# A change to a kernel

A Trainium2 kernel in raw Bass for eight cores. Each change is traced through the code before it is run; then its result is given, and at the end why.

## The inputs

From the reference program:

~~~python
kernel_name = 'mk_prb_d1_jaxref_1024_2764e6'
~~~

The reference program's inputs, by name, type and shape, before any split over the cores:

~~~text
L0_attn_x: float32 [8, 4096, 1024]
L0_attn_W_in: float32 [4192, 1024]
L0_attn_W_dt: float32 [2048, 64]
L0_attn_b_dt: float32 [2048]
L0_attn_A_log: float32 [2048, 16]
L0_attn_D: float32 [2048]
L0_attn_conv_w: float32 [2048, 1, 4]
L0_attn_conv_b: float32 [2048]
L0_attn_W_out: float32 [1024, 2048]
L0_attn_ln_g: float32 [1024]
L0_attn_ln_b: float32 [1024]
L0_ffn_CB: float32 [1024, 1024]
L0_ffn_SCB: float32 [1024]
L0_ffn_bias: float32 [1024]
~~~

## The kernel

This version passes the check below. Parts that the changes do not touch are left out, as marked.

~~~python
import math
import numpy as np
from contextlib import ExitStack
import concourse.bass as bass
import concourse.mybir as mybir
from concourse.bass_utils import run_bass_kernel_spmd
F32 = mybir.dt.float32
F32R = mybir.dt.float32r
BF16 = mybir.dt.bfloat16
AF = mybir.ActivationFunctionType
ALU = mybir.AluOpType
L, D, DI, NS, RK = 4096, 1024, 2048, 16, 64
NJ = DI // 128
NK = D // 128
T = 1024
NW = L // T
NTB = T // 128
NSTEP = NW * NJ
NG = NSTEP * NS
NB = NG // 4
EPS = 1e-5
def build_nc():
# ... lines 23 to 28 left out
    Wx = din("Wx", [NJ, 128, NK * 128])
    Wz = din("Wz", [NJ, 128, NK * 128])
    Wpre_in = din("Wpre_in", [128, NK * 96])
    Wdt_in = din("Wdt_in", [RK, DI])
    WoU = din("WoU", [6, 128, 8 * 512])
# ... lines 34 to 39 left out
    lnrow = din("lnrow", [4, D])
    out = nc.dram_tensor("out", [L, D], F32, kind="ExternalOutput").ap()
    h_WoU = dscr("h_WoU", [6, 128, 8 * 512], BF16)
    h_xnT = dscr("h_xnT", [128, NK, L], BF16)
    h_C = dscr("h_C", [NW, NS, T], BF16)
    h_yg = dscr("h_yg", [128, NJ, L], BF16)
    stk = ExitStack()
    ent = stk.enter_context
    with stk:
        def sem(name):
            return ent(nc.semaphore(name))
        def sb(name, shape, dtype):
# ... lines 52 to 71 stand in the diff
        qO = [sem("qOa"), sem("qOb"), sem("qOc")]
        qWT = sem("qWT")
        A_neg = sb("A_neg", [128, NJ * NS], F32)
# ... lines 75 to 81 stand in the diff
        identb = sb("identb", [128, 128], BF16)
        cns = sb("cns", [128, 4], F32)
        lng = sb("lng", [128, D], F32)
        lnb = sb("lnb", [128, D], F32)
# ... lines 86 to 97 stand in the diff
        st1 = sb("st1", [128, NW * NTB, 4], F32)
        dtp = [sb("dtp_a", [RK, T], BF16), sb("dtp_b", [RK, T], BF16)]
        Cev = sb("Cev", [80, 128], BF16)
        Btn = [sb("Btn_a", [128, NTB, NS], BF16), sb("Btn_b", [128, NTB, NS], BF16)]
        BD = sb("BD", [128, NS, NTB, 128], BF16)
        xs = sb("xs", [128, T + 4], F32R)
# ... lines 104 to 120 stand in the diff
        rr = sb("rr", [128, D], F32)
        ff = sb("ff", [128, D], F32)
        st2 = sb("st2", [128, 8], F32)
        pXt = [ent(nc.psum_tensor("pX_a", [128, T], F32)), ent(nc.psum_tensor("pX_b", [128, T], F32))]
        pYt = ent(nc.psum_tensor("pY_t", [128, T], F32))
        pM = ent(nc.psum_tensor("pM_t", [128, T], F32))
        M0, M1 = pM[:, 0:512], pM[:, 512:1024]
# ... lines 128 to 133 left out
        def o_step(s):
            return s - NJ if NJ <= s < NSTEP else None
        def ln2_step(s):
            q = o_step(s - 1)
            return q // 2 if q is not None and q % 2 == 1 else None
        NOQ = (NW - 1) * NJ
# ... lines 140 to 149 stand in the diff
            else:
                eng.wait_ge(qX1[2], 16 * (i - NTB + 1))
        def T_wait(eng, i):
            if i < NTB:
                eng.wait_ge(qT[i % 2], 16 * (i // 2 + 1))
            else:
                eng.wait_ge(qT[0], 16 * (NTB // 2 + i - NTB + 1))
# ... lines 157 to 162 left out
        def x2_wait(eng, i):
            if i < NOT:
                eng.wait_ge(qX2[0], 16 * (i + 1))
            else:
                k = i - NOT
                eng.wait_ge(qX2[k % 2], 16 * ((NOT if k % 2 == 0 else 0) + k // 2 + 1))
# ... lines 169 to 177 left out
        def _(sync):
            sync.dma_start(out=identf[:], in_=ident).then_inc(qC, 16)
            sync.dma_start(out=A_neg[:], in_=A_logr).then_inc(qC, 16)
            sync.dma_start(out=convw[:], in_=convw_c).then_inc(qC, 16)
            sync.dma_start(out=convb[:], in_=convb_c).then_inc(qC, 16)
            sync.dma_start(out=bdt[:], in_=bdt_c).then_inc(qC, 16)
# ... lines 184 to 191 stand in the diff
                if i + 2 < NTB:
                    sync.dma_start(out=xin_of(i)[:], in_=x[tok(i + 2), :]).then_inc(qX1[i % 2], 16)
                T_wait(sync, i)
# ... lines 195 to 211 stand in the diff
                else:
                    sync.wait_ge(qWS, 16 * 6)
                src = h_WoU[u % 6].rearrange("p (k o) -> p k o", o=512)
                sync.dma_start(out=wo[u % 2][:], in_=src).then_inc(qWO[u % 2], 16)
            for s in range(-1, NSTEP):
# ... lines 217 to 225 stand in the diff
                    if i > NTB:
                        sync.wait_ge(pLN, i)
                        sync.wait_ge(qXS[1], 16 * (i - NTB))
# ... lines 229 to 252 stand in the diff
                q = o_step(s)
                if q is not None:
                    wo_load(3 * q + 2)
# ... lines 256 to 261 stand in the diff
            sync.wait_ge(pX, NG)
            for u in range(4):
                sync.dma_start(out=wo_tail(u), in_=h_WoU[u].rearrange("p (k o) -> p k o", o=512)).then_inc(qWT, 16)
            for k in range(NTB):
                i = NOT + k
                sync.wait_ge(vO, k + 1)
                sync.dma_start(out=out[tok(i), :], in_=out_tail[k % 2][:]).then_inc(qO[k % 2], 16)
            sync.wait_ge(qO[2], 16 * NOT)
# ... lines 270 to 272 left out
        def _(tensor):
            tensor.wait_ge(qCW, 32)
            tensor.wait_ge(vC, 1)
            def ln_small(i):
                src = xnT[:, :, tok(i)] if i < NTB else xnTt[:]
# ... lines 278 to 289 left out
            def do_X(g):
# ... lines 291 to 294 left out
                if s % NJ == 0:
                    if w == 0:
                        tensor.wait_ge(vBD, n + 1)
                    else:
                        tensor.wait_ge(gBD, (w - 1) * NS + n + 1)
                if g >= 2:
                    tensor.wait_ge(vS, g - 1)
                for tb in range(NTB):
                    ins = tensor.matmul(pXt[g % 2][:, tok(tb)], dtuT[s % 2][:, tb, :], BD[:, n, tb, :], start=True, stop=True)
                ins.then_inc(pX, 1)
            def do_y(b):
                s, q = divmod(b, 4)
# ... lines 307 to 316 stand in the diff
                        hs = slice(h * 512, (h + 1) * 512)
                        ins = tensor.matmul(pYt[:, hs], identb[:], hb[b % 2][:, k, hs], start=False, stop=(q == 3 and k == 3))
                ins.then_inc(pY, 1)
            for s in range(-1, NSTEP):
                w, j = divmod(s, NJ)
                p = s + 1
                pw, pj = divmod(p, NJ)
                q = o_step(s)
                more = p < NSTEP
# ... lines 326 to 336 stand in the diff
                                tensor.wait_ge(aOY, o_step(s - 1) + 1)
                            elif s >= 0:
# ... lines 339 to 347 stand in the diff
                        tensor.wait_ge(gK, p + 1)
                        tensor.wait_ge(aXS, p + 1)
                        for h in range(2):
                            for k in range(4):
                                ins = tensor.matmul((M0, M1)[h], kdiag[:, k, :], xs[:, h * 512 + k:h * 512 + k + 512], start=(k == 0), stop=(k == 3))
                        ins.then_inc(pCV, 1)
                    if more and n == 6:
                        tensor.wait_ge(aU, p + 1)
                        if pj == 0:
                            tensor.wait_ge(aSM, NTB * (pw + 1))
                        for h in range(2):
                            ins = tensor.matmul((M0, M1)[h], Wdt[:, tok(pj)], dtp[pw % 2][:, h * 512:(h + 1) * 512], start=True, stop=True)
# ... lines 360 to 393 stand in the diff
            tensor.wait_ge(aOY, NOQ)
            tensor.wait_ge(aOF, NOQ)
            tensor.wait_ge(vS, NG)
            for k in range(NTB):
                i = NOT + k
                po, pf = pO_tail[k % 2]
# ... lines 400 to 402 left out
                for h in range(2):
                    hs = slice(h * 512, (h + 1) * 512)
                    for jj in range(NJ):
                        ins = tensor.matmul(po[:, hs], ygt_tail[k % 2][:, jj, :], wo_tail(3 * h + jj // 8)[:, jj % 8, :], start=(jj == 0), stop=(jj == 15))
                ins.then_inc(pT, 1)
                if k >= 2:
                    tensor.wait_ge(vT2, k - 1)
                for h in range(2):
                    hs = slice(h * 512, (h + 1) * 512)
                    for kk in range(NK):
                        ins = tensor.matmul(pf[:, hs], xnT[:, kk, tok(k)], wo_tail(3 * h + 2)[:, kk, :], start=(kk == 0), stop=(kk == 7))
# ... lines 414 to 423 stand in the diff
            def rstd(dst, src, mid, eps, done, k):
                scalar.activation(out=mid, in_=src, func=AF.Ln, scale=cns[:, 0:1], bias=eps).then_inc(done, 1)
                scalar.wait_ge(done, 2 * k + 1)
                scalar.activation(out=dst, in_=mid, func=AF.Exp, scale=-0.5).then_inc(done, 1)
            def rstd1(i):
                scalar.activation(out=st[:, 4:5], in_=st[:, 3:4], func=AF.Ln, scale=cns[:, 0:1], bias=cns[:, 1:2]).then_inc(aRS, 1)
                scalar.wait_ge(aRS, 2 * i + 1)
# ... lines 431 to 433 left out
            def ln_small(i):
# ... lines 435 to 437 left out
                scalar.copy(out=dtp[wb][:, tok(i % NTB)], in_=ps[0:RK, 0:128])
                if i >= 1:
                    scalar.wait_ge(qCS, 16 * i)
                scalar.copy(out=Cev[64:80, :], in_=ps[64:80, 0:128])
                scalar.copy(out=Btn[wb][:, i % NTB, :], in_=ps[:, 128:144]).then_inc(aSM, 1)
            for i in range(NTB):
# ... lines 444 to 450 stand in the diff
                    ln_small(i - 1)
# ... lines 452 to 457 stand in the diff
                pw, pj = divmod(p, NJ)
                more = p < NSTEP
                qp = o_step(s - 1)
                t1 = ln1_step(s)
                ts = lnsmall_step(s)
                t2 = ln2_step(s)
                for n in range(NS):
# ... lines 465 to 539 stand in the diff
                scalar.wait_ge(vR, k + 1)
                stats(out_tail[k % 2][:], st2, nst).then_inc(aS2, 1)
                nst += 1
                scalar.wait_ge(vT2, k + 1)
                rstd(st2[:, 5:6], st2[:, 3:4], st2[:, 4:5], cns[:, 1:2], aR2, NOT + k)
        @block.vector
        def _(vector):
            vector.memset(cns[:, 0:1], 1.0 / D)
            vector.memset(cns[:, 1:2], EPS)
# ... lines 549 to 560 stand in the diff
            vector.tensor_scalar(out=A_neg[:], in0=A_neg[:], scalar1=-1.0, scalar2=None, op0=ALU.mult).then_inc(vC, 1)
            tiny = 0
            for i in range(NTB):
                vector.wait_ge(aST, i + 1)
                vector.tensor_scalar(out=st[:, 2:3], in0=st[:, 0:1], scalar1=-1.0 / D, scalar2=None, op0=ALU.mult).then_inc(vK, 1)
                tiny += 1
# ... lines 567 to 579 left out
            def scan(g):
                s, n = divmod(g, NS)
                w, j = divmod(s, NJ)
                b = g // 4
                vector.wait_ge(pX, g + 1)
                vector.wait_ge(aE, g + 1)
                if n % 4 == 0:
                    if b >= 2:
                        vector.wait_ge(pY, b - 1)
# ... lines 589 to 595 stand in the diff
                w, j = divmod(s, NJ)
                vector.wait_ge(vS, 4 * b + 4)
                if w + 1 < NW:
# ... lines 599 to 613 stand in the diff
                po, pf = pO_tail[k % 2]
                xr, rt = xres_tail[k % 2], out_tail[k % 2]
                if k >= 2:
                    vector.wait_ge(qO[k % 2], 16 * (k // 2))
                elif k == 0:
                    vector.wait_ge(qO[2], 16 * NOT)
# ... lines 620 to 643 left out
                vector.scalar_tensor_tensor(out=rt[:], in0=rt[:], scalar=st2[:, 5:6], in1=ff[:],
                                            op0=ALU.mult, op1=ALU.add).then_inc(vK, 1)
                small += 1
                vector.wait_ge(vK, small)
                vector.wait_ge(gXB, k + 1)
                vector.tensor_tensor(out=rt[:], in0=rt[:], in1=xr[:], op=ALU.add).then_inc(vO, 1)
        @block.gpsimd
        def _(gpsimd):
# ... lines 652 to 672 stand in the diff
                p = s + 1
# ... lines 674 to 752 stand in the diff
                    gpsimd.dma_start(out=out[tok(t2), :], in_=rr[:]).then_inc(qO[2], 16)
                if t1 is not None:
                    gpsimd.wait_ge(aRS, 2 * t1 + 2)
                    gpsimd.wait_ge(gTI, t1 - NTB + 1)
                    T_wait(gpsimd, t1 - 1)
                    gpsimd.tensor_copy(out=st1[:, t1, 1:2], in_=st[:, 2:3])
                    gpsimd.tensor_scalar(out=xn[:], in0=xin[:], scalar1=st[:, 2:3], scalar2=st1[:, t1, 0:1],
                                         op0=ALU.add, op1=ALU.mult).then_inc(gXN, 1)
                if q is not None and q % 2 == 0:
                    i = q // 2
                    if i >= 1:
                        gpsimd.wait_ge(gO, i)
                    gpsimd.dma_start(out=xres[:], in_=x[tok(i), :]).then_inc(qX2[0], 16)
                nx = ln1_step(s + 1)
                if nx is not None:
# ... lines 768 to 782 stand in the diff
                i = NOT + k
                if k >= 2:
                    gpsimd.wait_ge(pT, 2 * k - 3)
                gpsimd.dma_start(out=ygt_tail[k % 2], in_=h_yg[:, :, tok(i)]).then_inc(qYT[k % 2], 16)
                if k == 0:
                    gpsimd.wait_ge(gO, NOT)
# ... lines 789 to 809 left out
        hs = slice(h * 512, (h + 1) * 512)
# ... lines 811 to 842 left out
~~~

## The check

Each version is built for the chip and then run in the instruction-level simulator with its race detector on. The run must end, and the outputs must be finite and agree with the reference within bounds. A version can fail by a data race, a semaphore race, a deadlock, NaN or inf, wrong values, a read of memory that it has not written, or a refusal by the build. The simulator fills memory that was never written with NaN and refuses most reads of bytes that still belong to an earlier tile.

## Change 1, to the kernel above

~~~diff
--- before.py
+++ after.py
@@ -52,20 +52,19 @@
             return ent(nc.sbuf_tensor(name, shape, dtype))
         pX, pY, pXS, pCV, pDT, pLN, pZ, pOU, pT = [sem(n) for n in (
             "pX", "pY", "pXS", "pCV", "pDT", "pLN", "pZ", "pOU", "pT")]
-        aC, aE, aXS, aU, aDT, aZ, aYS, aOY, aOF, aST, aRS, aSM, aS2, aR2, aSQ, aV = [sem(n) for n in (
-            "aC", "aE", "aXS", "aU", "aDT", "aZ", "aYS", "aOY", "aOF", "aST", "aRS", "aSM", "aS2", "aR2", "aSQ", "aV")]
+        aC, aE, aXS, aU, aDT, aZ, aYS, aOY, aOF, aST, aRS, aSM, aS2, aR2, aSQ, aV, aFR = [sem(n) for n in (
+            "aC", "aE", "aXS", "aU", "aDT", "aZ", "aYS", "aOY", "aOF", "aST", "aRS", "aSM", "aS2", "aR2", "aSQ", "aV", "aFR")]
         vC, vS, vK, vH, vTI, vXN, vBD, vR, vT2, vO = [sem(n) for n in (
             "vC", "vS", "vK", "vH", "vTI", "vXN", "vBD", "vR", "vT2", "vO")]
-        gK, gHU, gDT, gDTU, gYG, gBD, gTI, gXN, gR, gT2, gO, gSEQ, gXB = [sem(n) for n in (
-            "gK", "gHU", "gDT", "gDTU", "gYG", "gBD", "gTI", "gXN", "gR", "gT2", "gO", "gSEQ", "gXB")]
-        qC, qCW, qWS, qXW, qCS, qXL = [sem(n) for n in ("qC", "qCW", "qWS", "qXW", "qCS", "qXL")]
+        gK, gHU, gDT, gDTU, gYG, gBD, gTI, gXN, gR, gT2, gO, gSEQ, gXB, gFF, gLN, gDD = [sem(n) for n in (
+            "gK", "gHU", "gDT", "gDTU", "gYG", "gBD", "gTI", "gXN", "gR", "gT2", "gO", "gSEQ", "gXB", "gFF", "gLN", "gDD")]
+        qC, qCW, qWS, qXW, qCS, qXL, qLN, qWx, qWz, qYS = [sem(n) for n in (
+            "qC", "qCW", "qWS", "qXW", "qCS", "qXL", "qLN", "qWx", "qWz", "qYS")]
         qX1 = [sem("qX1a"), sem("qX1b"), sem("qX1c")]
         qT = [sem("qTa"), sem("qTb")]
         qXS = [sem("qXSa"), sem("qXSb")]
-        qW = [sem("qWa"), sem("qWb")]
-        qCB = [sem("qCBa"), sem("qCBb")]
+        qCB = [sem("qCBa"), sem("qCBb"), sem("qCBc"), sem("qCBd")]
         qDT = [sem("qDTa"), sem("qDTb")]
-        qYS = [sem("qYSa"), sem("qYSb")]
         qWO = [sem("qWOa"), sem("qWOb")]
         qYT = [sem("qYTa"), sem("qYTb")]
         qX2 = [sem("qX2a"), sem("qX2b")]
@@ -75,7 +74,6 @@
         convw = sb("convw", [128, NJ * 4], F32)
         convb = sb("convb", [128, NJ], F32)
         bdt = sb("bdt", [128, NJ], F32)
-        bdt60 = sb("bdt60", [128, NJ], F32)
         Dcol = sb("Dcol", [128, NJ], F32)
         Dhl = sb("Dhl", [128, NJ, 2], BF16)
         identf = sb("identf", [128, 128], F32)
@@ -86,12 +84,11 @@
         scb = sb("scb", [128, D], F32)
         Wpre = sb("Wpre", [128, NK, 96], BF16)
         Wdt = sb("Wdt", [RK, DI], BF16)
-        wx = [sb("wx_a", [128, NK, 128], BF16), sb("wx_b", [128, NK, 128], BF16)]
-        wz = [sb("wz_a", [128, NK, 128], BF16), sb("wz_b", [128, NK, 128], BF16)]
+        wx = sb("wx", [128, NK, 128], BF16)
+        wz = sb("wz", [128, NK, 128], BF16)
         wo = [sb("wo_a", [128, 8, 512], BF16), sb("wo_b", [128, 8, 512], BF16)]
         xin = sb("xin", [128, D], F32)
         xn = sb("xn", [128, D], BF16)
-        junk = sb("junk", [128, D], BF16)
         xnT = sb("xnT", [128, NK, T], BF16)
         xnTt = sb("xnTt", [128, NK, 128], BF16)
         st = sb("st", [128, 8], F32)
@@ -104,17 +101,16 @@
         hist = sb("hist", [128, NJ, 4], F32R)
         kdiag = sb("kdiag", [128, 4, 128], F32R)
         ddiag = [sb("ddiag_a", [128, 2, 128], BF16), sb("ddiag_b", [128, 2, 128], BF16)]
-        ut = [sb("ut_a", [128, T], BF16), sb("ut_b", [128, T], BF16)]
+        ut = sb("ut", [128, T], BF16)
         dt = [sb("dt_a", [128, T], BF16), sb("dt_b", [128, T], BF16)]
         dtu = sb("dtu", [128, T], BF16)
         dtuT = [sb("dtuT_a", [128, NTB, 128], BF16), sb("dtuT_b", [128, NTB, 128], BF16)]
         sz = [sb("sz_a", [128, T], BF16), sb("sz_b", [128, T], BF16)]
-        dA = [sb("dA_" + c, [128, T], F32) for c in "abcd"]
+        dA = [sb("dA_" + c, [128, T], F32) for c in "abc"]
         hb = [sb("hb_a", [128, 4, T], BF16), sb("hb_b", [128, 4, T], BF16)]
         carry = sb("carry", [128, NJ * NS], BF16)
-        Cbc = [sb("Cbc_a", [128, 4, T], BF16), sb("Cbc_b", [128, 4, T], BF16)]
+        Cbc = sb("Cbc", [128, NS, T], BF16)
         ysb = sb("ysb", [128, T], F32)
-        yg = [sb("yg_a", [128, T], BF16), sb("yg_b", [128, T], BF16)]
         ygt = sb("ygt", [128, NJ, 128], BF16)
         xnt = sb("xnt", [128, NK, 128], BF16)
         xres = sb("xres", [128, D], F32)
@@ -140,10 +136,12 @@
         NOT = NOQ // 2
         def tok(i):
             return slice(i * 128, (i + 1) * 128)
+        def h_C_of(i):
+            return h_C[i // NTB][:, tok(i % NTB)]
         def xin_of(i):
             return (xin, xres)[i % 2] if i < NTB else xin
         def xn_of(i):
-            return (xn, yg[0])[i % 2] if i < NTB else xn
+            return (xn, sz[0])[i % 2] if i < NTB else xn
         def x1_wait(eng, i):
             if i < NTB:
                 eng.wait_ge(qX1[i % 2], 16 * (i // 2 + 1))
@@ -184,8 +182,6 @@
             sync.dma_start(out=Dcol[:], in_=D_c).then_inc(qC, 16)
             for i in range(2):
                 sync.dma_start(out=xin_of(i)[:], in_=x[tok(i), :]).then_inc(qX1[i % 2], 16)
-            for r, dst in enumerate((lng, lnb, scb, ff)):
-                sync.dma_start(out=dst[:], in_=lnrow[r:r + 1, :].to_broadcast([128, D])).then_inc(qC, 16)
             for i in range(NTB):
                 sync.wait_ge(vXN, i + 1)
                 sync.dma_start_transpose(out=xnT[:, :, tok(i)], in_=xn_of(i)[:]).then_inc(qT[i % 2], 16)
@@ -195,17 +191,16 @@
                 sync.dma_start(out=h_xnT[:, :, tok(i)], in_=xnT[:, :, tok(i)]).then_inc(qXS[0], 16)
                 if i >= 1:
                     sync.wait_ge(aSM, i)
-                    sync.dma_start(out=h_C[(i - 1) // NTB][:, tok((i - 1) % NTB)], in_=Cev[64:80, :]).then_inc(qCS, 16)
+                    sync.dma_start(out=h_C_of(i - 1), in_=Cev[64:80, :]).then_inc(qCS, 16)
             sync.wait_ge(aSM, NTB)
-            sync.dma_start(out=h_C[0][:, tok(NTB - 1)], in_=Cev[64:80, :]).then_inc(qCS, 16)
-            def cbc_load(b):
-                w, q = b // (4 * NJ), b % 4
-                if b % (4 * NJ) == 0:
+            sync.dma_start(out=h_C_of(NTB - 1), in_=Cev[64:80, :]).then_inc(qCS, 16)
+            def cbc_load(w, q):
+                if q == 0:
                     sync.wait_ge(qCS, 16 * NTB * (w + 1))
-                if b >= 2:
-                    sync.wait_ge(vH, b - 1)
+                if w >= 1:
+                    sync.wait_ge(vH, 4 * (NJ * w - 1) + q + 1)
                 src = h_C[w][4 * q:4 * q + 4, :].unsqueeze(0).to_broadcast([128, 4, T])
-                sync.dma_start(out=Cbc[b % 2][:], in_=src).then_inc(qCB[b % 2], 16)
+                sync.dma_start(out=Cbc[:, 4 * q:4 * q + 4, :], in_=src).then_inc(qCB[q], 16)
             def wo_load(u):
                 if u >= 2:
                     sync.wait_ge(pOU, u - 1)
@@ -217,9 +212,10 @@
                 w, j = divmod(s, NJ)
                 p = s + 1
                 if s == -1:
-                    cbc_load(0)
-                if s >= 0:
-                    cbc_load(4 * s + 1)
+                    for q in range(4):
+                        cbc_load(0, q)
+                if s >= 1 and j == 0:
+                    cbc_load(w, 3)
                 i = ln1_step(s - 1)
                 if i is not None:
                     sync.wait_ge(gXN, i - NTB + 1)
@@ -229,24 +225,17 @@
                     sync.dma_start_transpose(out=xnTt[:], in_=xn[:]).then_inc(qT[0], 16)
                     T_wait(sync, i)
                     sync.dma_start(out=h_xnT[:, :, tok(i)], in_=xnTt[:]).then_inc(qXS[1], 16)
-                if s >= 0:
-                    cbc_load(4 * s + 2)
+                if j == NJ - 1 and 0 <= s and w + 1 < NW:
+                    cbc_load(w + 1, 0)
+                    cbc_load(w + 1, 1)
+                if i is not None:
+                    sync.wait_ge(aSM, i + 1)
+                    sync.dma_start(out=h_C_of(i), in_=Cev[64:80, :]).then_inc(qCS, 16)
                 if p < NSTEP:
                     sync.wait_ge(gDTU, p + 1)
                     if p >= 2:
                         sync.wait_ge(pX, 16 * (p - 1))
                     sync.dma_start_transpose(out=dtuT[p % 2][:], in_=dtu[:]).then_inc(qDT[p % 2], 16)
-                if s >= 0:
-                    cbc_load(4 * s + 3)
-                if i is not None:
-                    sync.wait_ge(aSM, i + 1)
-                    sync.dma_start(out=h_C[i // NTB][:, tok(i % NTB)], in_=Cev[64:80, :]).then_inc(qCS, 16)
-                if j == NJ - 2 and 0 <= s and w + 1 < NW:
-                    sync.wait_ge(pZ, p + 1)
-                    sync.wait_ge(qXS[1], 16 * NTB * (w + 1))
-                    sync.dma_start(out=xnT[:], in_=h_xnT[:, :, (w + 1) * T:(w + 2) * T]).then_inc(qXW, 16)
-                if 0 <= s and 4 * s + 4 < NB:
-                    cbc_load(4 * s + 4)
                 if s == NJ - 1:
                     wo_load(0)
                     wo_load(1)
@@ -256,6 +245,12 @@
                     if q + 1 < NOQ:
                         wo_load(3 * q + 3)
                         wo_load(3 * q + 4)
+                if j == NJ - 1 and 0 <= s and w + 1 < NW:
+                    cbc_load(w + 1, 2)
+                if j == NJ - 2 and 0 <= s and w + 1 < NW:
+                    sync.wait_ge(pZ, p + 1)
+                    sync.wait_ge(qXS[1], 16 * NTB * (w + 1))
+                    sync.dma_start(out=xnT[:], in_=h_xnT[:, :, (w + 1) * T:(w + 2) * T]).then_inc(qXW, 16)
             for u in (4, 5):
                 sync.wait_ge(pOU, 3 * NOQ)
                 sync.dma_start(out=wo_tail(u), in_=h_WoU[u].rearrange("p (k o) -> p k o", o=512)).then_inc(qWT, 16)
@@ -307,10 +302,11 @@
                 if q == 0:
                     if s >= 1:
                         tensor.wait_ge(aYS, s)
+                    tensor.wait_ge(gDD, s + 1)
                     for h in range(2):
                         hs = slice(h * 512, (h + 1) * 512)
                         for r in range(2):
-                            tensor.matmul(pYt[:, hs], ddiag[s % 2][:, r, :], ut[s % 2][:, hs], start=(r == 0), stop=False)
+                            tensor.matmul(pYt[:, hs], ddiag[s % 2][:, r, :], ut[:, hs], start=(r == 0), stop=False)
                 tensor.wait_ge(vH, b + 1)
                 for k in range(4):
                     for h in range(2):
@@ -326,11 +322,9 @@
                 for n in range(NS):
                     if 0 <= 16 * s + n + 1 < NG:
                         do_X(16 * s + n + 1)
-                    if s >= 0 and n % 4 == 1 and 4 * s + n // 4 >= 1:
-                        do_y(4 * s + n // 4 - 1)
                     if more and n in (0, 1, 2):
                         if n == 0:
-                            tensor.wait_ge(qW[p % 2], 32 * (p // 2 + 1))
+                            tensor.wait_ge(qWx, 16 * (p + 1))
                             if pw >= 1 and pj == 0:
                                 tensor.wait_ge(qXW, 16 * pw)
                             if o_step(s - 1) is not None:
@@ -339,9 +333,9 @@
                                 tensor.wait_ge(aZ, p)
                         if n == 1 and o_step(s - 1) is not None:
                             tensor.wait_ge(aOF, o_step(s - 1) + 1)
+                        h = 0 if n == 0 else 1
                         for k in range(*((0, 8), (0, 4), (4, 8))[n]):
-                            h = 0 if n == 0 else 1
-                            ins = tensor.matmul((M0, M1)[h], wx[p % 2][:, k, :], xnT[:, k, h * 512:(h + 1) * 512], start=(k == 0), stop=(k == NK - 1))
+                            ins = tensor.matmul((M0, M1)[h], wx[:, k, :], xnT[:, k, h * 512:(h + 1) * 512], start=(k == 0), stop=(k == NK - 1))
                         if n == 2:
                             ins.then_inc(pXS, 1)
                     if more and n == 4:
@@ -360,34 +354,38 @@
                         ins.then_inc(pDT, 1)
                     i = lnsmall_step(s)
                     if n == 7 and i is not None:
-                        tensor.wait_ge(aDT, p + 1)
+                        if more:
+                            tensor.wait_ge(aFR, p + 1)
                         ln_small(i)
                     if more and n in (8, 9, 10):
                         if n == 8:
-                            tensor.wait_ge(aDT, p + 1)
+                            tensor.wait_ge(qWz, 16 * (p + 1))
+                            tensor.wait_ge(aFR, p + 1)
                             if i is not None:
                                 tensor.wait_ge(aSM, i + 1)
                         h = 0 if n == 8 else 1
                         for k in range(*{8: (0, 8), 9: (0, 4), 10: (4, 8)}[n]):
-                            ins = tensor.matmul((M0, M1)[h], wz[p % 2][:, k, :], xnT[:, k, h * 512:(h + 1) * 512], start=(k == 0), stop=(k == NK - 1))
+                            ins = tensor.matmul((M0, M1)[h], wz[:, k, :], xnT[:, k, h * 512:(h + 1) * 512], start=(k == 0), stop=(k == NK - 1))
                         if n == 10:
                             ins.then_inc(pZ, 1)
-                    if q is not None and n in (12, 13, 14, 15):
-                        if n == 12:
+                    if q is not None and n in (11, 12, 13, 14):
+                        if n == 11:
                             if more:
                                 tensor.wait_ge(aZ, p + 1)
                             yt_wait(tensor, q // 2)
                             tensor.wait_ge(qXL, 16 * (q // 2 + 1))
-                        u = 3 * q + {12: 0, 13: 1, 14: 1, 15: 2}[n]
+                        u = 3 * q + {11: 0, 12: 1, 13: 2, 14: 2}[n]
                         tensor.wait_ge(qWO[u % 2], 16 * (u // 2 + 1))
-                        for k in range(*{12: (0, 8), 13: (0, 4), 14: (4, 8), 15: (0, 8)}[n]):
-                            if n == 15:
+                        for k in range(*{11: (0, 8), 12: (0, 8), 13: (0, 4), 14: (4, 8)}[n]):
+                            if n >= 13:
                                 ins = tensor.matmul(M1, xnt[:, k, :], wo[u % 2][:, k, :], start=(k == 0), stop=(k == 7))
                             else:
                                 jj = k + 8 * (u % 3)
                                 ins = tensor.matmul(M0, ygt[:, jj, :], wo[u % 2][:, k, :], start=(jj == 0), stop=(jj == 15))
                         if n != 13:
                             ins.then_inc(pOU, 1)
+                    if s >= 0 and n % 4 == 1 and 4 * s + n // 4 >= 1:
+                        do_y(4 * s + n // 4 - 1)
             do_y(NB - 1)
             tensor.wait_ge(qWT, 16 * 6)
             tensor.wait_ge(aYS, NSTEP)
@@ -414,10 +412,10 @@
                 ins.then_inc(pT, 1)
         @block.scalar
         def _(scalar):
-            scalar.wait_ge(qC, 16 * 10)
+            scalar.wait_ge(qC, 16 * 6)
             scalar.wait_ge(vC, 1)
             scalar.activation(out=A_neg[:], in_=A_neg[:], func=AF.Exp).then_inc(aC, 1)
-            def stats(src, dst, k):
+            def stats(src, dst, k, junk=xn):
                 scalar.activation(out=junk[:], in_=src, func=AF.Square, accum_out=dst[:, 1:2]).then_inc(aSQ, 1)
                 scalar.wait_ge(aSQ, k + 1)
                 return scalar.activation(out=junk[:], in_=src, func=AF.Identity, accum_out=dst[:, 0:1])
@@ -444,7 +442,9 @@
                 x1_wait(scalar, i)
                 if i >= 1:
                     scalar.wait_ge(vXN, i)
-                stats(xin_of(i)[:], st, i).then_inc(aST, 1)
+                if i >= 2:
+                    T_wait(scalar, i - 2)
+                stats(xin_of(i)[:], st, i, xn_of(i)).then_inc(aST, 1)
                 scalar.wait_ge(vTI, i + 1)
                 rstd1(i)
                 if i >= 1:
@@ -452,6 +452,7 @@
             ln_small(NTB - 1)
             scalar.wait_ge(vC, 2)
             nst = NTB
+            last_T = NTB - 2
             for s in range(-1, NSTEP + 1):
                 w, j = divmod(s, NJ)
                 p = s + 1
@@ -465,75 +466,74 @@
                     g = 16 * s + n
                     if 0 <= g < NG:
                         if n == 0:
-                            scalar.wait_ge(gDT, 2 * s + 2)
-                        if g >= 4:
-                            scalar.wait_ge(vS, g - 3)
-                        scalar.activation(out=dA[g % 4][:], in_=dt[s % 2][:], func=AF.Exp,
+                            scalar.wait_ge(gDT, s + 1)
+                        if g >= 3:
+                            scalar.wait_ge(vS, g - 2)
+                        scalar.activation(out=dA[g % 3][:], in_=dt[s % 2][:], func=AF.Exp,
                                           scale=A_neg[:, j * NS + n:j * NS + n + 1]).then_inc(aE, 1)
+                    if n == 1 and qp is not None:
+                        scalar.wait_ge(pOU, 3 * qp + 2)
+                        if qp >= 1:
+                            scalar.wait_ge(gR, qp)
+                        scalar.activation(out=ff[:, 0:512], in_=M0, func=AF.Identity, scale=st1[:, qp // 2, 2:3],
+                                          bias=st1[:, qp // 2, 1:2]).then_inc(aOY, 1)
                     if n == 2 and qp is not None:
-                        h = qp % 2
-                        hs = slice(h * 512, (h + 1) * 512)
-                        scalar.wait_ge(pOU, 3 * qp + 2)
-                        if qp >= 2:
-                            scalar.wait_ge(qO[2], 16 * (qp // 2))
-                        scalar.activation(out=rr[:, hs], in_=M0, func=AF.Identity, scale=st1[:, qp // 2, 2:3],
-                                          bias=st1[:, qp // 2, 1:2]).then_inc(aOY, 1)
-                    if n == 3 and qp is not None:
-                        h = qp % 2
-                        hs = slice(h * 512, (h + 1) * 512)
                         scalar.wait_ge(pOU, 3 * qp + 3)
-                        if qp >= 2:
-                            scalar.wait_ge(gO, qp // 2)
-                        scalar.copy(out=ff[:, hs], in_=M1).then_inc(aOF, 1)
-                    if n == 5 and s >= 1:
+                        if qp >= 1:
+                            scalar.wait_ge(gFF, qp)
+                        scalar.copy(out=ff[:, 512:1024], in_=M1).then_inc(aOF, 1)
+                    if n == 4 and s >= 1:
                         scalar.wait_ge(pY, 4 * s)
-                        if s >= 2:
-                            scalar.wait_ge(gYG, s - 1)
+                        scalar.wait_ge(aDT, min(s + 1, NSTEP))
                         scalar.copy(out=ysb[:], in_=pYt[:]).then_inc(aYS, 1)
-                    if n == 6 and more:
+                    if n == 5 and more:
                         scalar.wait_ge(pXS, p + 1)
                         if p >= 1:
                             scalar.wait_ge(pCV, p)
                             scalar.wait_ge(gHU, p)
                         scalar.copy(out=xs[:, 3:3 + T], in_=pM[:]).then_inc(aXS, 1)
-                    if n == 7 and t2 is not None:
-                        scalar.wait_ge(gR, t2 + 1)
+                    if n == 6 and t2 is not None:
+                        scalar.wait_ge(gR, 2 * t2 + 2)
+                        T_wait(scalar, last_T)
                         stats(rr[:], st2, nst).then_inc(aS2, 1)
                         nst += 1
-                    if n == 8 and more:
+                    if n == 7 and more:
                         scalar.wait_ge(pCV, p + 1)
-                        if p >= 2:
-                            scalar.wait_ge(pY, 4 * (p - 2) + 1)
-                            scalar.wait_ge(gDTU, p - 1)
-                        scalar.activation(out=ut[p % 2][:], in_=pM[:], func=AF.Silu,
+                        if p >= 1:
+                            scalar.wait_ge(pY, 4 * (p - 1) + 1)
+                            scalar.wait_ge(gDTU, p)
+                        scalar.activation(out=ut[:], in_=pM[:], func=AF.Silu,
                                           bias=convb[:, pj:pj + 1]).then_inc(aU, 1)
-                    if n == 10 and more:
+                    if n == 9 and more:
                         scalar.wait_ge(pDT, p + 1)
-                        if p >= 2:
-                            scalar.wait_ge(gDTU, p - 1)
+                        if s >= 1:
+                            scalar.wait_ge(gYG, s)
+                        scalar.activation(out=ysb[:], in_=pM[:], func=AF.Abs, bias=bdt[:, pj:pj + 1]).then_inc(aV, 1)
                         if p >= 1:
                             scalar.wait_ge(qDT[(p - 1) % 2], 16 * ((p - 1) // 2 + 1))
-                        scalar.activation(out=dtu[:], in_=pM[:], func=AF.Relu,
-                                          bias=bdt60[:, pj:pj + 1]).then_inc(aV, 1)
+                        scalar.activation(out=dtu[:], in_=pM[:], func=AF.Relu, bias=bdt[:, pj:pj + 1]).then_inc(aFR, 1)
+                    if n == 10 and more:
                         scalar.wait_ge(aV, 2 * p + 1)
-                        scalar.activation(out=pM[:], in_=pM[:], func=AF.Exp, bias=bdt[:, pj:pj + 1]).then_inc(aV, 1)
+                        scalar.activation(out=ysb[:], in_=ysb[:], func=AF.Exp, scale=-1.0).then_inc(aV, 1)
                         scalar.wait_ge(aV, 2 * p + 2)
-                        scalar.activation(out=dt[p % 2][:], in_=pM[:], func=AF.Ln, bias=cns[:, 2:3]).then_inc(aDT, 1)
-                    if n == 11 and ts is not None:
+                        scalar.activation(out=dt[p % 2][:], in_=ysb[:], func=AF.Ln, bias=cns[:, 2:3]).then_inc(aDT, 1)
+                    if n == 10 and ts is not None:
                         ln_small(ts)
+                    if n == 11 and t2 is not None:
+                        scalar.wait_ge(gT2, t2 + 1)
+                        rstd(st2[:, 5:6], st2[:, 3:4], st2[:, 4:5], st1[:, t2, 3:4], aR2, t2)
                     if n == 12 and t1 is not None:
                         x1_wait(scalar, t1)
+                        T_wait(scalar, last_T)
                         stats(xin[:], st, nst).then_inc(aST, 1)
                         nst += 1
-                    if n == 13 and t2 is not None:
-                        scalar.wait_ge(gT2, t2 + 1)
-                        rstd(st2[:, 5:6], st2[:, 3:4], st2[:, 4:5], st1[:, t2, 3:4], aR2, t2)
-                    if n == 14 and more:
+                        last_T = t1
+                    if n == 13 and more:
                         scalar.wait_ge(pZ, p + 1)
                         if p >= 2:
-                            scalar.wait_ge(gYG, p - 1)
+                            scalar.wait_ge(qYS, 16 * (p - 1))
                         scalar.activation(out=sz[p % 2][:], in_=pM[:], func=AF.Silu).then_inc(aZ, 1)
-                    if n == 15 and t1 is not None:
+                    if n == 14 and t1 is not None:
                         scalar.wait_ge(gTI, t1 - NTB + 1)
                         rstd1(t1)
             for k in range(NTB):
@@ -549,12 +549,9 @@
             vector.memset(cns[:, 2:3], 1.0)
             vector.memset(cns[:, 3:4], math.log(EPS))
             vector.memset(hist[:].bitcast(F32).rearrange("p a b -> p (a b)"), 0.0)
-            vector.wait_ge(qC, 16 * 10)
+            vector.wait_ge(qC, 16 * 6)
             vector.tensor_copy(out=identb[:], in_=identf[:])
-            vector.tensor_copy(out=Dhl[:, :, 0], in_=Dcol[:])
-            vector.tensor_scalar(out=bdt60[:], in0=bdt[:], scalar1=60.0, scalar2=None, op0=ALU.subtract)
-            vector.tensor_scalar(out=scb[:], in0=scb[:], scalar1=1.0 / 127.0, scalar2=None, op0=ALU.mult)
-            vector.tensor_tensor(out=lnb[:], in0=lnb[:], in1=ff[:], op=ALU.add).then_inc(vC, 1)
+            vector.tensor_copy(out=Dhl[:, :, 0], in_=Dcol[:]).then_inc(vC, 1)
             vector.wait_ge(vC, 1)
             vector.tensor_tensor(out=Dhl[:, :, 1], in0=Dcol[:], in1=Dhl[:, :, 0], op=ALU.subtract)
             vector.wait_ge(aC, 1)
@@ -589,7 +586,7 @@
                     if w >= 1:
                         vector.wait_ge(vK, tiny + b - 4 * NJ + 1)
                 first = 0.0 if w == 0 else carry[:, j * NS + n:j * NS + n + 1]
-                vector.tensor_tensor_scan(out=hb[b % 2][:, n % 4, :], data0=dA[g % 4][:], data1=pXt[g % 2][:],
+                vector.tensor_tensor_scan(out=hb[b % 2][:, n % 4, :], data0=dA[g % 3][:], data1=pXt[g % 2][:],
                                           initial=first, op0=ALU.mult, op1=ALU.add).then_inc(vS, 1)
             def times_C(b):
                 s, q = divmod(b, 4)
@@ -599,15 +596,17 @@
                     c0 = j * NS + 4 * q
                     vector.tensor_copy(out=carry[:, c0:c0 + 4], in_=hb[b % 2][:, :, T - 1]).then_inc(vK, 1)
                     vector.wait_ge(vK, tiny + b + 1)
-                vector.wait_ge(qCB[b % 2], 16 * (b // 2 + 1))
+                if j == 0:
+                    vector.wait_ge(qCB[q], 16 * (w + 1))
                 vector.tensor_tensor(out=hb[b % 2][:].rearrange("p a b -> p (a b)"),
                                      in0=hb[b % 2][:].rearrange("p a b -> p (a b)"),
-                                     in1=Cbc[b % 2][:].rearrange("p a b -> p (a b)"), op=ALU.mult).then_inc(vH, 1)
+                                     in1=Cbc[:, 4 * q:4 * q + 4, :].rearrange("p a b -> p (a b)"), op=ALU.mult).then_inc(vH, 1)
             for g in range(NG):
                 scan(g)
                 if g % 4 == 0 and g >= 4:
                     times_C(g // 4 - 1)
             times_C(NB - 1)
+            vector.wait_ge(gLN, 1)
             small = tiny + NB - 4 * NJ
             for k in range(NTB):
                 i = NOT + k
@@ -652,21 +651,29 @@
             gpsimd.dma_start(out=Wpre[:], in_=Wpre_in.rearrange("p (k c) -> p k c", c=96)).then_inc(qCW, 16)
             gpsimd.dma_start(out=Wdt[:], in_=Wdt_in).then_inc(qCW, 16)
             seq = 0
-            def w_load(p):
-                if p >= 2:
-                    gpsimd.wait_ge(pZ, p - 1)
-                j = p % NJ
-                gpsimd.dma_start(out=wx[p % 2][:], in_=Wx[j].rearrange("p (k c) -> p k c", c=128)).then_inc(qW[p % 2], 16)
-                gpsimd.dma_start(out=wz[p % 2][:], in_=Wz[j].rearrange("p (k c) -> p k c", c=128)).then_inc(qW[p % 2], 16)
+            def wx_load(p):
+                if p >= 1:
+                    gpsimd.wait_ge(pXS, p)
+                gpsimd.dma_start(out=wx[:], in_=Wx[p % NJ].rearrange("p (k c) -> p k c", c=128)).then_inc(qWx, 16)
+            def wz_load(p):
+                if p >= 1:
+                    gpsimd.wait_ge(pZ, p)
+                gpsimd.dma_start(out=wz[:], in_=Wz[p % NJ].rearrange("p (k c) -> p k c", c=128)).then_inc(qWz, 16)
+            def build_BD(s, n0, n1):
+                w = s // NJ
+                for n in range(n0, n1):
+                    gpsimd.wait_ge(pX, 16 * s + n + 1)
+                    gpsimd.tensor_tensor(out=BD[:, n, :, :], in0=identb[:].unsqueeze(1).to_broadcast([128, NTB, 128]),
+                                         in1=Btn[(w + 1) % 2][:, :, n].unsqueeze(2).to_broadcast([128, NTB, 128]),
+                                         op=ALU.mult).then_inc(gBD, 1)
             def row_stats(t, done):
                 gpsimd.tensor_scalar(out=t[:, 2:3], in0=t[:, 0:1], scalar1=-1.0 / D, scalar2=0.0,
                                      op0=ALU.mult, op1=ALU.add).then_inc(gSEQ, 1)
                 gpsimd.wait_ge(gSEQ, seq + 1)
                 gpsimd.tensor_scalar(out=t[:, 3:4], in0=t[:, 0:1], scalar1=t[:, 2:3], scalar2=t[:, 1:2],
                                      op0=ALU.mult, op1=ALU.add).then_inc(done, 1)
-            w_load(0)
-            for u in range(6):
-                gpsimd.dma_start(out=h_WoU[u], in_=WoU[u]).then_inc(qWS, 16)
+            wx_load(0)
+            wz_load(0)
             gpsimd.wait_ge(vC, 2)
             for s in range(-1, NSTEP + 1):
                 w, j = divmod(s, NJ)
@@ -674,79 +681,88 @@
                 pw, pj = divmod(p, NJ)
                 more = p < NSTEP
                 q = o_step(s)
+                qp = o_step(s - 1)
                 t1 = ln1_step(s)
                 t2 = ln2_step(s)
+                turn = j == NJ - 1 and 0 <= s and w + 1 < NW
                 if more:
                     if p >= 1:
                         gpsimd.wait_ge(pCV, p)
                     gpsimd.tensor_tensor(out=kdiag[:], in0=identf[:].unsqueeze(1).to_broadcast([128, 4, 128]),
                                          in1=convw[:, 4 * pj:4 * pj + 4].unsqueeze(2).to_broadcast([128, 4, 128]), op=ALU.mult)
+                    if p >= 1:
+                        gpsimd.wait_ge(gHU, p)
+                    gpsimd.tensor_copy(out=xs[:, 0:3], in_=hist[:, pj, 0:3]).then_inc(gK, 1)
                     if p >= 2:
                         gpsimd.wait_ge(pY, 4 * (p - 2) + 1)
                     gpsimd.tensor_tensor(out=ddiag[p % 2][:], in0=identb[:].unsqueeze(1).to_broadcast([128, 2, 128]),
-                                         in1=Dhl[:, pj, :].unsqueeze(2).to_broadcast([128, 2, 128]), op=ALU.mult)
-                    if p >= 1:
-                        gpsimd.wait_ge(gHU, p)
-                    gpsimd.tensor_copy(out=xs[:, 0:3], in_=hist[:, pj, 0:3]).then_inc(gK, 1)
-                if p + 1 < NSTEP:
-                    w_load(p + 1)
-                if t2 is not None:
-                    gpsimd.wait_ge(aOY, 2 * t2 + 2)
-                    x2_wait(gpsimd, t2)
-                    gpsimd.tensor_tensor(out=rr[:], in0=xres[:], in1=rr[:], op=ALU.add).then_inc(gR, 1)
+                                         in1=Dhl[:, pj, :].unsqueeze(2).to_broadcast([128, 2, 128]), op=ALU.mult).then_inc(gDD, 1)
+                if qp is not None:
+                    i, h = divmod(qp, 2)
+                    hs = slice(h * 512, (h + 1) * 512)
+                    x2_wait(gpsimd, i)
+                    if h == 0 and i >= 1:
+                        gpsimd.wait_ge(qO[2], 16 * i)
+                    gpsimd.wait_ge(aOY, qp + 1)
+                    gpsimd.tensor_tensor(out=rr[:, hs], in0=xres[:, hs], in1=ff[:, 0:512], op=ALU.add).then_inc(gR, 1)
+                    gpsimd.wait_ge(aOF, qp + 1)
+                    gpsimd.tensor_tensor(out=ff[:, 512:1024], in0=ff[:, 512:1024], in1=scb[:, hs], op=ALU.mult)
+                    gpsimd.wait_ge(gR, qp + 1)
+                    gpsimd.tensor_tensor(out=xres[:, hs], in0=xres[:, hs], in1=lnb[:, hs], op=ALU.add).then_inc(gSEQ, 1)
+                    seq += 1
+                    gpsimd.wait_ge(gSEQ, seq)
+                    gpsimd.tensor_tensor(out=xres[:, hs], in0=xres[:, hs], in1=ff[:, 512:1024], op=ALU.add).then_inc(gFF, 1)
                 if more:
                     gpsimd.wait_ge(gK, p + 1)
                     gpsimd.wait_ge(aXS, p + 1)
                     gpsimd.tensor_copy(out=hist[:, pj, 0:3], in_=xs[:, T:T + 3]).then_inc(gHU, 1)
+                if p + 1 < NSTEP:
+                    wx_load(p + 1)
+                if turn:
+                    build_BD(s, 0, 2)
                 if 1 <= s:
                     gpsimd.wait_ge(aYS, s)
                     gpsimd.wait_ge(aZ, s)
-                    if s >= 3:
-                        gpsimd.wait_ge(qYS[(s - 1) % 2], 16 * ((s - 1) // 2))
                     pv = s - 1
                     vw, vj = divmod(pv, NJ)
-                    gpsimd.tensor_tensor(out=yg[pv % 2][:], in0=ysb[:], in1=sz[pv % 2][:], op=ALU.mult).then_inc(gYG, 1)
+                    gpsimd.tensor_tensor(out=sz[pv % 2][:], in0=ysb[:], in1=sz[pv % 2][:], op=ALU.mult).then_inc(gYG, 1)
                     gpsimd.wait_ge(gYG, s)
-                    gpsimd.dma_start(out=h_yg[:, vj, vw * T:(vw + 1) * T], in_=yg[pv % 2][:]).then_inc(qYS[pv % 2], 16)
+                    gpsimd.dma_start(out=h_yg[:, vj, vw * T:(vw + 1) * T], in_=sz[pv % 2][:]).then_inc(qYS, 16)
                 if q is not None and q % 2 == 0:
                     i = q // 2
                     if i >= 1:
                         gpsimd.wait_ge(pOU, 3 * q)
                     if i % NTB == 0:
-                        gpsimd.wait_ge(qYS[0], 16 * (NJ // 2) * (i // NTB + 1))
-                        gpsimd.wait_ge(qYS[1], 16 * (NJ // 2) * (i // NTB + 1))
+                        gpsimd.wait_ge(qYS, 16 * NJ * (i // NTB + 1))
                     if i == 0:
                         gpsimd.wait_ge(qXS[0], 16 * NTB)
                     gpsimd.dma_start(out=ygt[:], in_=h_yg[:, :, tok(i)]).then_inc(qYT[0], 16)
                     gpsimd.dma_start(out=xnt[:], in_=h_xnT[:, :, tok(i)]).then_inc(qXL, 16)
+                if turn:
+                    build_BD(s, 2, 5)
                 if t2 is not None:
                     gpsimd.wait_ge(aS2, t2 + 1)
                     row_stats(st2, gT2)
                     seq += 1
                 if more:
                     gpsimd.wait_ge(aDT, p + 1)
-                    gpsimd.tensor_scalar(out=dt[p % 2][:], in0=dt[p % 2][:], scalar1=60.0, scalar2=None,
-                                         op0=ALU.min).then_inc(gDT, 1)
-                    gpsimd.wait_ge(gDT, 2 * p + 1)
                     gpsimd.tensor_tensor(out=dt[p % 2][:], in0=dt[p % 2][:], in1=dtu[:], op=ALU.add).then_inc(gDT, 1)
-                    gpsimd.wait_ge(gDT, 2 * p + 2)
-                    gpsimd.tensor_tensor(out=dtu[:], in0=dt[p % 2][:], in1=ut[p % 2][:], op=ALU.mult).then_inc(gDTU, 1)
+                    gpsimd.wait_ge(gDT, p + 1)
+                    gpsimd.tensor_tensor(out=dtu[:], in0=dt[p % 2][:], in1=ut[:], op=ALU.mult).then_inc(gDTU, 1)
                 if t1 is not None:
                     gpsimd.wait_ge(aST, t1 + 1)
                     row_stats(st, gTI)
                     seq += 1
+                if turn:
+                    build_BD(s, 5, 9)
                 if t2 is not None:
-                    gpsimd.wait_ge(aOF, 2 * t2 + 2)
-                    gpsimd.tensor_tensor(out=ff[:], in0=ff[:], in1=scb[:], op=ALU.mult)
-                    gpsimd.tensor_tensor(out=xres[:], in0=xres[:], in1=lnb[:], op=ALU.add)
                     gpsimd.wait_ge(aR2, 2 * t2 + 2)
+                    gpsimd.wait_ge(gFF, 2 * t2 + 2)
                     gpsimd.tensor_scalar(out=rr[:], in0=rr[:], scalar1=st2[:, 2:3], scalar2=st2[:, 5:6],
                                          op0=ALU.add, op1=ALU.mult).then_inc(gSEQ, 1)
                     gpsimd.wait_ge(gSEQ, seq + 1)
                     gpsimd.tensor_tensor(out=rr[:], in0=rr[:], in1=lng[:], op=ALU.mult).then_inc(gSEQ, 1)
-                    gpsimd.wait_ge(gSEQ, seq + 2)
-                    gpsimd.tensor_tensor(out=rr[:], in0=rr[:], in1=ff[:], op=ALU.add).then_inc(gSEQ, 1)
-                    seq += 3
+                    seq += 2
                     gpsimd.wait_ge(gSEQ, seq)
                     gpsimd.tensor_tensor(out=rr[:], in0=rr[:], in1=xres[:], op=ALU.add).then_inc(gO, 1)
                     gpsimd.wait_ge(gO, t2 + 1)
@@ -768,15 +784,22 @@
                     if nx > NTB:
                         gpsimd.wait_ge(gXN, nx - NTB)
                     gpsimd.dma_start(out=xin[:], in_=x[tok(nx), :]).then_inc(qX1[2], 16)
-                if j == NJ - 1 and 0 <= s and w + 1 < NW:
-                    gpsimd.wait_ge(aSM, NTB * (w + 2))
-                    for n in range(NS):
-                        gpsimd.wait_ge(pX, 16 * s + n + 1)
-                        gpsimd.tensor_tensor(out=BD[:, n, :, :], in0=identb[:].unsqueeze(1).to_broadcast([128, NTB, 128]),
-                                             in1=Btn[(w + 1) % 2][:, :, n].unsqueeze(2).to_broadcast([128, NTB, 128]),
-                                             op=ALU.mult).then_inc(gBD, 1)
-            gpsimd.wait_ge(qYS[0], 16 * (NSTEP // 2))
-            gpsimd.wait_ge(qYS[1], 16 * (NSTEP // 2))
+                if p + 1 < NSTEP:
+                    wz_load(p + 1)
+                if s in (1, 3, 5, 7, 9, 11):
+                    u = s // 2
+                    gpsimd.dma_start(out=h_WoU[u], in_=WoU[u]).then_inc(qWS, 16)
+                if s == 2:
+                    for r, dst in enumerate((lng, lnb, scb, ff)):
+                        gpsimd.dma_start(out=dst[:], in_=lnrow[r:r + 1, :].to_broadcast([128, D])).then_inc(qLN, 16)
+                if s == 4:
+                    gpsimd.wait_ge(qLN, 16 * 4)
+                    gpsimd.tensor_scalar(out=scb[:], in0=scb[:], scalar1=1.0 / 127.0, scalar2=0.0, op0=ALU.mult, op1=ALU.add)
+                    gpsimd.tensor_tensor(out=lnb[:], in0=lnb[:], in1=ff[:], op=ALU.add).then_inc(gLN, 1)
+                    gpsimd.wait_ge(gLN, 1)
+                if turn:
+                    build_BD(s, 9, NS)
+            gpsimd.wait_ge(qYS, 16 * NSTEP)
             gpsimd.wait_ge(pY, NB)
             gpsimd.wait_ge(pOU, 3 * NOQ)
             for k in range(NTB):
~~~

### Trace

1. The hunks in order.
   - Semaphores: aFR, gFF, gLN, gDD, qLN, qWx and qWz are added; qCB grows from two to four; qW is dropped and qYS becomes single.
   - SBUF: bdt60, junk, yg, the second wx, wz and ut, and the fourth dA go; Cbc becomes [128,16,T].
   - Sync: the lnrow loads leave. C is loaded once per window and quarter, the h_C store moves before the dtuT transpose, and the xnT load moves to the end of the step.
   - Tensor: single wx, wz and ut, aFR in place of aDT, the output projection at n 11 to 14, and do_y last in each n.
   - Scalar: junk is xn, dA mod 3, softplus as Abs/Exp/Ln plus Relu, and later slots shift.
   - Vector: less setup, dA mod 3, qCB per window.
   - GpSimd: split weight loads, the residual by halves, gating in place in sz, BD built in pieces, h_WoU and lnrow loaded in the loop.

2. Space, per partition. Cbc goes from 16384 to 32768 bytes. Removed: wx 2048, wz 2048, junk 2048, ut 2048, yg 4096, dA 4096, bdt60 64, in all 16448. The net is 64 bytes less.

3. Setup. qC is now awaited at 96: identf, A_neg, convw, convb, bdt and Dcol are six DMAs. vC reaches 1 on the Dhl copy, after identb on the same queue, and GpSimd and scalar wait for vC 2 before the main loop. lng, lnb, scb and ff load at s=2; GpSimd waits `qLN, 16 * 4` at s=4, and their first use is at s=17. Vector waits `gLN, 1` before the tail.

4. Prologue junk. stats(i) writes xn_of(i), whose last reader is transpose i-2. `T_wait(scalar, i - 2)` precedes it: i=2 waits qT[0] 16, i=7 waits qT[1] 48. Transpose i cannot be issued before stats(i), so the counts are exact. In the main loop last_T starts at 6 (qT[0] 64) and becomes t1 after the stats at n=12. Transpose t1 follows gXN of that step and is waited for before the next junk write.

5. Does `cbc_load(w + 1, 0)` wait for an h_C store issued after it on the same queue? At s=15 it wants qCS 16*16, and the store of tile i now follows it. ln1_step is left out. However, at s=14 sync waits `qXS[1], 16 * NTB * (w + 1)` on its own xnTt stores, before and after the change, so all eight tiles pass through sync by s=14, and their h_C stores with them. No store remains at s=15.

6. Could the store's aSM wait, now before dtuT, block? Tile i reaches scalar in ln_small at n=10. In the old order a store waiting for the next step's n=11 would have held cbc_load(4s+4), then times_C and the scans, and so that same n=11. Hence ln_small of i runs no later than step s, and dtuT is needed only at do_X(16s+16), n=15.

7. build_BD lost `aSM, NTB * (w + 2)`; who orders the Btn reads? By step 6 the last ln_small is at s=14 or earlier. Tensor waits aSM i+1 at n=8 before pZ, and GpSimd waits pZ in wz_load at the end of that step, before s=15. BD[n] is overwritten after pX 16s+n+1, its last reader in the window. do_X of the next window waits gBD, and pieces 0-2, 2-5, 5-9 and 9-16 keep n order.

8. Cbc. A reload of quarter q for window 1 waits vH 60+q+1, which is times_C(60+q), its last reader. times_C(64) waits qCB[0] 32; that load needs times_C(60), done after scan 244. Quarter 2 is issued after the wo loads, whose last wait is a pOU at n=14 of step 15; quarter 3 waits vH 64, done after scan 256, and is needed by times_C(67). No cycle.

9. dA: exp g waits vS g-2, so scan g-3 has finished with the slot. ut: written at n=7 after pY 4(p-1)+1 and gDTU p. do_y(4s) is issued at tensor n=5 and needs aYS s (scalar n=4), gDD s+1 and times_C(4s), done after scan 16s+4. All precede scalar n=7, and conv's successor at n=6 waits aU only afterwards.

10. Softplus. Abs into ysb at n=9 waits `gYG, s`. GpSimd's path to that gYG needs aOY, aOF, aXS, pXS, aYS and, on a turn, pX 16s+2, all earlier than n=9. Relu into dtu waits qDT of p-1, then raises aFR; both pM reads are over when tensor reuses M0 and M1. Ln reads ysb after aV 2p+2; the ysb copy at n=4 waits aDT s+1. dt is summed in GpSimd (gDT p+1), and exps wait gDT s+1. relu(x)+ln(1+exp(-|x|)) stays finite.

11. sz. Gating writes sz[pv%2] in place, then DMAs it. Scalar at n=13 waits qYS 16*(p-1), covering pv=p-2, issued in step s=p-1. The next DMA needs aYS p from the following step, so no foreign increment can meet the wait. The ygt load at s=16 waits 256, exactly the DMAs issued.

12. Tensor n=11 waits aZ p+1 from scalar n=13. Scalar needs vS 16s+11, so scan 16s+10 and do_X(16s+10), issued at n=9; pY 4s+1 comes from n=5. gT2 at n=11 needs aS2 from n=6. No cycle. u = 3q, 3q+1, 3q+2 with pOU at 11, 12 and 14 matches the `3 * qp + 2` and `+ 3` waits.

13. Residual. ff halves are guarded by gR qp and gFF qp; rr by qO[2] 16*i. xres is altered only after gR qp+1 and added after gSEQ; seq rises by 1 there, 1 per row_stats and 2 in the tail of t2. The ff multiply has no increment of its own; the lnb add behind it on GpSimd raises the gSEQ that its reader waits for.

14. The tail views (wo_tail, out_tail, ygt_tail) are in left-out lines; none is changed by the diff.

15. No fault found. The riskiest new access is Btn read without aSM, closed by tensor's `aSM, i + 1` before pZ and GpSimd's `gpsimd.wait_ge(pZ, p)`. The unseen tail views keep some doubt. The forecast is a pass.

Verdict before the run: it passes the check (chance of passing: 77 in 100).

### Result

The version failed with a data race.

~~~text
RaceCondition: Single-core race (core 0)
WRITE(ysb) without proper synchronization with prior op READ(ysb) which is Pool instruction #1221, but this WRITE is only synchronized with Pool instructions through #1220.
Prior Instruction I-30537 :  PL TensorTensor out=[dt.bfloat16@sz_a_set:[[1024, 128], [1, 1024]]] in=[dt.float32@ysb_set:[[1024, 128], [1, 1024]], dt.bfloat16@sz_a_set:[[1024, 128], [1, 1024]]] op=AluOpType.mult  update:S[gYG]++1
Current Instruction I-23147 : ACT TensorCopy out=[dt.float32@ysb_set:[[1024, 128], [1, 1024]]] in=[dt.float32@pY_t_set:[[1024, 128], [1, 1024]]]  update:S[aYS]++1
~~~

## Trying a fix

The write is scalar's ysb copy at n=4; the unordered prior read is GpSimd's gating multiply into sz_a. Since the change, scalar's only wait on gYG stands before the Abs at n=9, inside `if more`. At s=63, p=64 and `more` is false, so scalar does not wait for gYG 63, raised by the gating of pv=62, whose slot is sz[0]. At s=64 the copy waits pY 256 and aDT 64 only. Scalar's last Pool wait is `gFF, qp` with 47, raised by the xres add directly before that gating: consistent with #1220 against #1221. The line set off is the copy's replaced gYG wait. The repair must order every copy after gYG s-1; standing at the copy, it also covers the last step. No other printed place shows this slip.

~~~diff
--- before.py
+++ after.py
@@ -486,4 +486,6 @@
                         scalar.wait_ge(pY, 4 * s)
                         scalar.wait_ge(aDT, min(s + 1, NSTEP))
+                        if s >= 2:
+                            scalar.wait_ge(gYG, s - 1)
                         scalar.copy(out=ysb[:], in_=pYt[:]).then_inc(aYS, 1)
                     if n == 5 and more:
~~~

The copy at s=64 now waits gYG 63. GpSimd raises it in step 63 after aYS 63, aZ 63 and the residual waits for qp 46, all supplied by scalar or by GpSimd itself and its own DMAs before step 64, so no cycle arises; for s below 64 the count was already awaited at n=9. No space or count changes. The remaining risk is a second fault in the tail, whose views stand in left-out lines; the message comes late in the kernel, which favours a pass. Chance of passing: 84 in 100.

The patched version passed the check.

The run confirms that the added wait on gYG closes the race and brings no deadlock; the patched version was not run on a chip. The patch cures the fault. Below s=64 the wait is already met at n=9, so only the last copy gains an edge, and no part of the change is given up. A wait for gYG 63 placed after the loop's n=9 block for s=63 would serve as well.

## Why change 1 failed

The deciding rule is in the code: a wait inside a guarded block orders nothing on a trip where the guard is false. Before the change, `if s >= 2: scalar.wait_ge(gYG, s - 1)` stood directly at the copy and ran on every trip whose copy had an earlier gating read of `ysb` to wait for; the copy at s=1 had none. On a chip nothing orders the pair either, and the Trainium skill calls unsynchronised access to one memory a real hazard. Corruption needs Pool to lag by nearly a step; not run.

The trace in hindsight. Step 10 went wrong. It says "Abs into ysb at n=9 waits `gYG, s`" and "the ysb copy at n=4 waits aDT s+1", and treats ysb as closed. The first sentence protects the Abs write; the second protects Ln's read. The third pair, the copy's write against the gating read, was never tested. Step 15's "No fault found" rests on this gap and is false with it.

The diff shows the removed `scalar.wait_ge(gYG, s - 1)` directly above the copy. The loop is `range(-1, NSTEP + 1)`, so the copy outlives the guard `more`. Listing the removed wait and running the last two trips would have shown the gap, which the patched version closes.

The recounted numbers elsewhere hold: the 64 bytes saved, the dA slots, qYS at 256 and the Cbc counts. Step 8 has one harmless slip: at s=15 `o_step(s)` is None, and `wo_load(0)` and `wo_load(1)` wait on qWS, not on pOU. The pOU wait of n=14 before quarter 2 belongs to s=31 and s=47.

To carry over. When a change removes a wait before a buffer's write and leaves the cover to a wait in another, guarded block, run the loop's last trips, where the guard is false but the write still happens. List each reader of the buffer against each of its writers separately.
